# A change to a kernel

A Trainium2 kernel in Tile. Each change is traced through the code before it is run; then its result is given, and at the end why.

## The inputs

From the reference program:

~~~python
kernel_name = 'mk_flamingo_gated_d2_seqx_r4_b9f3e1'
~~~

The reference program's inputs, by name, type and shape:

~~~text
x: float32 [32, 112, 256]
ctx_512: float32 [32, 375, 128]
g_xattn: float32 [2]
g_ffn: float32 [2]
L0_xattn_Wq: float32 [256, 256]
L0_xattn_bq: float32 [256]
L0_xattn_Wk: float32 [128, 256]
L0_xattn_bk: float32 [256]
L0_xattn_Wv: float32 [128, 256]
L0_xattn_bv: float32 [256]
L0_xattn_Wo: float32 [256, 256]
L0_xattn_bo: float32 [256]
L0_ffn_wf: float32 [256, 256]
L0_ffn_uf: float32 [256, 256]
L0_ffn_bf: float32 [256]
L0_ffn_wi: float32 [256, 256]
L0_ffn_ui: float32 [256, 256]
L0_ffn_bi: float32 [256]
L0_ffn_wc: float32 [256, 256]
L0_ffn_uc: float32 [256, 256]
L0_ffn_bc: float32 [256]
L0_ffn_wo: float32 [256, 256]
L0_ffn_uo: float32 [256, 256]
L0_ffn_bo: float32 [256]
L0_ffn_in_c: float32 [256]
L1_xattn_Wq: float32 [256, 1024]
L1_xattn_Wk: float32 [128, 1024]
L1_xattn_Wv: float32 [128, 1024]
L1_xattn_Wo: float32 [1024, 256]
L1_xattn_bo: float32 [256]
L1_ffn_centroids: float32 [64, 256]
L1_ffn_expert_biases: float32 [64]
L1_ffn_Ws_up: float32 [256, 128]
L1_ffn_Ws_down: float32 [128, 256]
L1_ffn_W_up: float32 [64, 256, 128]
L1_ffn_W_down: float32 [64, 128, 256]
~~~

## The kernel

This version passes the check below. Parts that the changes do not touch are left out, as marked.

~~~python
from contextlib import ExitStack
import concourse.bass as bass
import concourse.tile as tile
from concourse import mybir
# ... lines 5 to 10 stand in the diff
PSUM = bass.MemoryType.PSUM
DRAM = bass.MemoryType.DRAM
B, S, D = 32, 112, 256
LKV, DC = 375, 128
NH = 16
KC, NKC = 125, 3
G = 4
NG = B // G
# ... lines 19 to 26 stand in the diff
R_BO0, R_BOF, R_BO1, R_EB, R_G = 0, 256, 512, 768, 832
NROW = 836
@with_exitstack
def flamingo_kernel(ctx: ExitStack, tc: tile.TileContext, a: dict, out: bass.AP):
    nc = tc.nc
    const = ctx.enter_context(tc.tile_pool(name="const", bufs=1))
    ident = const.tile([128, 128], F32, tag="ident", name="ident")
    make_identity(nc, ident)
    eps = const.tile([S, 1], F32, tag="eps", name="eps")
    nc.gpsimd.memset(eps, EPS)
    cols = const.tile([128, 14], F32, tag="cols", name="cols")
    nc.sync.dma_start(cols, a["cols"])
    rows = const.tile([S, NROW], F32, tag="rows", name="rows")
    nc.sync.dma_start(rows, a["rows"].partition_broadcast(S))
# ... lines 41 to 49 stand in the diff
        nc.vector.bn_aggr(stats[:, b, :], st)
    def inverse_std(tag):
        sd = small.tile([S, B], F32, tag="sd", name=f"sd_{tag}", bufs=1)
        nc.scalar.activation(sd, stats[:, :, 1], AF.Sqrt, bias=eps)
# ... lines 54 to 61 stand in the diff
                xn[:, j, :], xs[g][:, j, :], stats[:, b, 0:1], rstd[:, b : b + 1],
# ... lines 63 to 69 stand in the diff
                )
            nc.vector.tensor_copy(dst[:, c, :], pt)
    def add_gated(b, branch, gate):
        xb = xs[b // G][:, b % G, :]
        nc.vector.scalar_tensor_tensor(xb, branch, tg[:, gate : gate + 1], xb, ALU.mult, ALU.add)
        row_stats(b)
    def softmax_group(pools, tag, score):
        p = pools["p"].tile([S, G, LKV], F32, tag="p", name=f"p_{tag}")
        nmax = small.tile([S, 4], F32, tag="nmax", name=f"nmax_{tag}")
        tot = small.tile([S, 4], F32, tag="tot", name=f"tot_{tag}")
        for h in range(2):
            ps = pools["ps_s"].tile([S, 2, 512], F32, tag="s", name=f"ps_{tag}_{h}")
            for i in range(2):
                score(2 * h + i, ps[:, i, :LKV])
            nc.vector.tensor_reduce(
                nmax[:, 2 * h : 2 * h + 2], ps[:, :, :LKV], AX.X, ALU.max, negate=True
            )
            for i in range(2):
                j = 2 * h + i
                nc.scalar.activation(
                    p[:, j, :], ps[:, i, :LKV], AF.Exp,
                    bias=nmax[:, j : j + 1], accum_out=tot[:, j : j + 1],
                )
        inv = small.tile([S, 4], F32, tag="inv", name=f"inv_{tag}")
        nc.vector.reciprocal(inv, tot)
        for j in range(4):
            nc.vector.tensor_scalar(p[:, j, :], p[:, j, :], inv[:, j : j + 1], None, ALU.mult)
        return p
    def transposed_group(pools, tag, p, n):
        pT = pools["p"].tile([KC, NKC, 4 * S], F32, tag="pT", name=f"pT_{tag}")
        for kc in range(NKC):
            pt = pools["ps_t"].tile([KC, 4 * S], F32, tag="t", name=f"pt_{tag}_{kc}")
            for j in range(4):
                nc.tensor.transpose(
                    pt[:, j * S : (j + 1) * S], p[:, j, kc * KC : (kc + 1) * KC], ident[:S, :S]
                )
            if (n + kc) % 2:
                nc.scalar.copy(pT[:, kc, :], pt)
            else:
                nc.vector.tensor_copy(pT[:, kc, :], pt)
        return pT
    def output_rows(pools, tag, b, oT, w, nchunk, bias, gate):
        po = pools["ps_m"].tile([S, D], F32, tag="mm", name=f"po_{tag}_{b}")
        for c in range(nchunk):
            nc.tensor.matmul(
                po, oT[:, c, :], w[:, c, :], start=(c == 0), stop=(c == nchunk - 1)
            )
        t = work.tile([S, D], F32, tag="t", name=f"to_{tag}_{b}")
        nc.vector.tensor_tensor(t, po, rows[:, bias : bias + D], ALU.add)
        add_gated(b, t, gate)
    def run_attention(first, second):
        held = None
        for b in range(B):
            for g in range(4):
                p = first(b, g)
                if held is not None:
# ... lines 126 to 131 stand in the diff
        with ExitStack() as ph:
            wp = ph.enter_context(tc.tile_pool(name="w0", bufs=1))
            wq = wp.tile([128, 2, D], F32, tag="wq", name="wq0")
            wk = wp.tile([DC, D], F32, tag="wk", name="wk0")
            wv = wp.tile([DC, 2 * D], F32, tag="wv", name="wv0")
            wo = wp.tile([128, 2, D], F32, tag="wo", name="wo0")
            for g in range(NG):
                nc.sync.dma_start(
                    xs[g], a["x"][g * G : (g + 1) * G].rearrange("b s d -> s b d")
                )
                if g == 0:
                    nc.sync.dma_start(wq, a["wq0"].rearrange("(c p) m -> p c m", p=128))
                    nc.sync.dma_start(wk, a["wk0"])
                    nc.sync.dma_start(cts[0], a["ctxT"][:, 0:G, :])
                    nc.sync.dma_start(wv, a["wv0"])
                    nc.sync.dma_start(wo, a["wo0"].rearrange("(c p) m -> p c m", p=128))
            for g in range(1, NG):
                nc.sync.dma_start(cts[g], a["ctxT"][:, g * G : (g + 1) * G, :])
            par = wp.tile([128, 2], F32, tag="par", name="par")
            nc.vector.tensor_reduce(
                par, ident.rearrange("p (a r j) -> p r a j", r=2, j=16), AX.XY, ALU.add
            )
            nc.vector.tensor_scalar(par, par, 0.25, None, ALU.mult)
            pools = {
                "p": ph.enter_context(tc.tile_pool(name="p0", bufs=2)),
                "kv": ph.enter_context(tc.tile_pool(name="kv0", bufs=2)),
                "ps_s": ph.enter_context(tc.tile_pool(name="ps_s0", bufs=2, space=PSUM)),
                "ps_t": ph.enter_context(tc.tile_pool(name="ps_t0", bufs=2, space=PSUM)),
                "ps_m": ph.enter_context(tc.tile_pool(name="ps_m0", bufs=2, space=PSUM)),
            }
            kvp, ps_m = pools["kv"], pools["ps_m"]
            for b in range(B):
                row_stats(b)
            rstd = inverse_std("a0")
            live = {}
            def queries0(g):
                xT = kvp.tile([128, 2, GT], F32, tag="xT", name=f"xTa_{g}", bufs=1)
                normed_T(g, rstd, xT, ps_m, "a0")
                qm = kvp.tile([128, 2, 2, GT], F32, tag="qm", name=f"qm_{g}")
                for c in range(2):
                    pq = ps_m.tile([128, GT], F32, tag="mm", name=f"pq0_{g}_{c}")
                    for k in range(2):
                        nc.tensor.matmul(
                            pq, wq[:, k, c * 128 : (c + 1) * 128], xT[:, k, :],
                            start=(k == 0), stop=(k == 1),
                        )
                    for r in range(2):
                        nc.vector.tensor_scalar(
                            qm[:, c, r, :], pq, cols[:, C_BQ + c : C_BQ + c + 1],
                            par[:, r : r + 1], ALU.add, ALU.mult,
                        )
                live["q"] = qm
            def keys0(b):
                ct = cts[b // G][:, b % G, :]
                kT = kvp.tile([128, 2, LKV], F32, tag="kT", name=f"kT0_{b}")
                for c in range(2):
                    pk = ps_m.tile([128, LKV], F32, tag="mm", name=f"pk0_{b}_{c}")
# ... lines 189 to 194 left out
                v = kvp.tile([KC, NKC, 2 * D], F32, tag="v", name=f"v0_{b}")
                for kc in range(NKC):
                    pv = ps_m.tile([KC, 2 * D], F32, tag="mm", name=f"pv0_{b}_{kc}")
                    nc.tensor.matmul(
                        pv, ct[:, kc * KC : (kc + 1) * KC], wv, start=True, stop=True
                    )
                    nc.scalar.copy(v[:, kc, :], pv)
                oT = kvp.tile([128, 2, S], F32, tag="oT", name=f"oT0_{b}")
                live[b] = (kT, v, oT)
            def first0(b, g):
                if g == 0:
                    if b % G == 0:
                        queries0(b // G)
                    keys0(b)
                kT, qm, j0 = live[b][0], live["q"], (b % G) * S
                def score(j, dst):
                    h = 4 * g + j
                    c, r0 = h // 8, 32 * (h // 2 % 4)
                    nc.tensor.matmul(
                        dst, qm[r0 : r0 + 32, c, h % 2, j0 : j0 + S], kT[r0 : r0 + 32, c, :],
                        start=True, stop=True,
                    )
                return softmax_group(pools, f"a0_{b}_{g}", score)
            def second0(b, g, p):
                _, v, oT = live[b]
                pT = transposed_group(pools, f"a0_{b}_{g}", p, g)
                po = ps_m.tile([128, S], F32, tag="mm", name=f"pav0_{b}_{g}")
                c, base = g // 2, 64 * (g % 2)
                for i in range(2):
                    dst = po[base + 32 * i : base + 32 * i + 32, :]
                    for r in range(2):
                        j = 2 * i + r
                        h = 4 * g + j
                        for kc in range(NKC):
                            nc.tensor.matmul(
                                dst, v[:, kc, 32 * h : 32 * h + 32],
# ... lines 231 to 233 left out
                nc.vector.tensor_scalar(
                    oT[base : base + 64, c, :], po[base : base + 64, :],
                    cols[base : base + 64, C_BV + c : C_BV + c + 1], None, ALU.add,
                )
                if g == 3:
                    output_rows(pools, "a0", b, oT, wo, 2, R_BO0, 0)
                    del live[b]
            run_attention(first0, second0)
        with ExitStack() as ph:
            wp = ph.enter_context(tc.tile_pool(name="wr", bufs=1))
            wg = wp.tile([128, 2, 3 * D], F32, tag="wg", name="wg")
            ug = wp.tile([128, 2, 3 * D], F32, tag="ug", name="ug")
            wot = wp.tile([128, 2, D], F32, tag="wot", name="wot")
            uot = wp.tile([128, 2, D], F32, tag="uot", name="uot")
            for dst, name in ((wg, "wg"), (ug, "ug"), (wot, "wot"), (uot, "uot")):
                nc.sync.dma_start(dst, a[name].rearrange("(c p) m -> p c m", p=128))
            rp = ph.enter_context(tc.tile_pool(name="r", bufs=2))
            ps_g = ph.enter_context(tc.tile_pool(name="ps_g", bufs=2, space=PSUM))
            ps_m = ph.enter_context(tc.tile_pool(name="ps_mr", bufs=2, space=PSUM))
            rstd = inverse_std("r")
            xTs = []
            def norm_r(g):
                xT = wp.tile([128, 2, GT], F32, tag=f"xT{g}", name=f"xTr_{g}")
                normed_T(g, rstd, xT, ps_m, "r")
                xTs.append(xT)
            def from_x(t):
                ps = []
                for q in range(3):
                    pg = ps_g.tile([128, 2, S], F32, tag=f"g{q}", name=f"pg{q}_{t}")
                    for m in range(2):
                        for k in range(2):
                            nc.tensor.matmul(
                                pg[:, m, :], wg[:, k, q * D + m * 128 : q * D + m * 128 + 128],
                                xTs[t // G][:, k, (t % G) * S : (t % G + 1) * S],
                                start=(m == 0 and k == 0), stop=False, skip_group_check=True,
                            )
                    ps.append(pg)
                return ps
            cT = rp.tile([128, 2, S], F32, tag="c", name="c_init")
            nc.vector.tensor_copy(
                cT, cols[:, C_INC : C_INC + 2].unsqueeze(2).to_broadcast([128, 2, S])
# ... lines 275 to 277 left out
            for t in range(B):
                if t % G == 0 and t // G + 1 < NG:
                    norm_r(t // G + 1)
                gates = []
                for q in range(3):
                    for m in range(2):
                        for k in range(2):
                            nc.tensor.matmul(
                                ps[q][:, m, :],
                                ug[:, k, q * D + m * 128 : q * D + m * 128 + 128], cT[:, k, :],
                                start=False, stop=(m == 1 and k == 1), skip_group_check=True,
                            )
                    gt = rp.tile([128, 2, S], F32, tag=f"gate{q}", name=f"gate{q}_{t}")
                    for m in range(2):
                        nc.scalar.activation(
                            gt[:, m, :], ps[q][:, m, :], AF.Tanh if q == 0 else AF.Sigmoid,
                            bias=cols[:, C_BG + 2 * q + m : C_BG + 2 * q + m + 1],
                        )
                    gates.append(gt)
                if t + 1 < B:
                    ps = from_x(t + 1)
                tanh_g, sig_i, sig_f = gates
                nc.vector.tensor_tensor(tanh_g, tanh_g, sig_i, ALU.mult)
                nc.vector.tensor_tensor(sig_f, sig_f, cT, ALU.mult)
                cT = rp.tile([128, 2, S], F32, tag="c", name=f"c_{t}")
                nc.vector.tensor_tensor(cT, tanh_g, sig_f, ALU.add)
            pc = ps_m.tile([S, D], F32, tag="mm", name="pc")
            for k in range(2):
                nc.tensor.matmul(pc, cT[:, k, :], uot[:, k, :], start=(k == 0), stop=(k == 1))
            cterm = rp.tile([S, D], F32, tag="cterm", name="cterm", bufs=1)
            nc.vector.tensor_tensor(cterm, pc, rows[:, R_BOF : R_BOF + D], ALU.add)
            for t in range(B):
                po = ps_m.tile([S, D], F32, tag="mm", name=f"ph_{t}")
                for k in range(2):
                    nc.tensor.matmul(
                        po, xTs[t // G][:, k, (t % G) * S : (t % G + 1) * S], wot[:, k, :],
                        start=(k == 0), stop=(k == 1),
                    )
                h = work.tile([S, D], F32, tag="t", name=f"h_{t}")
                nc.vector.tensor_tensor(h, po, cterm, ALU.add)
                nc.scalar.activation(h, h, AF.Tanh)
                add_gated(t, h, 2)
        with ExitStack() as ph:
            wp = ph.enter_context(tc.tile_pool(name="w1", bufs=1))
            wq = wp.tile([128, 2, INNER], F32, tag="wq", name="wq1")
            wk = wp.tile([DC, INNER], F32, tag="wk", name="wk1")
            wv = wp.tile([DC, INNER], F32, tag="wv", name="wv1")
            wo = wp.tile([128, 8, D], F32, tag="wo", name="wo1")
            nc.sync.dma_start(wq, a["wq1"].rearrange("(c p) m -> p c m", p=128))
            nc.sync.dma_start(wk, a["wk1"])
            nc.sync.dma_start(wv, a["wv1"])
            nc.sync.dma_start(wo, a["wo1"].rearrange("(c p) m -> p c m", p=128))
            pools = {
                "p": ph.enter_context(tc.tile_pool(name="p1", bufs=2)),
                "kv": ph.enter_context(tc.tile_pool(name="kv1", bufs=2)),
                "ps_s": ph.enter_context(tc.tile_pool(name="ps_s1", bufs=2, space=PSUM)),
                "ps_t": ph.enter_context(tc.tile_pool(name="ps_t1", bufs=2, space=PSUM)),
# ... lines 335 to 340 stand in the diff
                if b % G == 0:
                    xT = kvp.tile([128, 2, GT], F32, tag="xT", name=f"xTb_{b}")
                    normed_T(b // G, rstd, xT, ps_m, "a1")
                    live["x"] = xT
                xT, t0 = live["x"], (b % G) * S
                qT = kvp.tile([128, 8, 2 * S], F32, tag="qT", name=f"qT1_{b}")
                for c in range(8):
                    pq = ps_m.tile([128, 2 * S], F32, tag="mm", name=f"pq1_{b}_{c}")
                    for k in range(2):
                        nc.tensor.matmul(
                            pq, wq[:, k, c * 128 : (c + 1) * 128], xT[:, k, t0 : t0 + 2 * S],
                            start=(k == 0), stop=(k == 1),
                        )
                    nc.vector.tensor_scalar(qT[:, c, :], pq, 0.125, None, ALU.mult)
                live["q"] = qT
            def first1(b, g):
                if g == 0:
                    if b % 2 == 0:
                        queries1(b)
                    live[b] = kvp.tile([128, 8, S], F32, tag="oT", name=f"oT1_{b}")
                ct = cts[b // G][:, b % G, :]
                kT = kvp.tile([128, 2, LKV], F32, tag="kT", name=f"kT1_{b}_{g}")
                for i in range(2):
                    c = 2 * g + i
                    pk = ps_m.tile([128, LKV], F32, tag="mm", name=f"pk1_{b}_{c}")
                    nc.tensor.matmul(
                        pk, wk[:, c * 128 : (c + 1) * 128], ct, start=True, stop=True
                    )
                    nc.scalar.copy(kT[:, i, :], pk)
                v = kvp.tile([KC, NKC, 256], F32, tag="v", name=f"v1_{b}_{g}")
                for kc in range(NKC):
                    pv = ps_m.tile([KC, 256], F32, tag="mm", name=f"pv1_{b}_{g}_{kc}")
                    nc.tensor.matmul(
                        pv, ct[:, kc * KC : (kc + 1) * KC], wv[:, g * 256 : (g + 1) * 256],
                        start=True, stop=True,
                    )
                    if kc == 1:
                        nc.vector.tensor_copy(v[:, kc, :], pv)
                    else:
                        nc.scalar.copy(v[:, kc, :], pv)
                qT, j0 = live["q"], (b % 2) * S
                def score(j, dst):
                    i, r0 = j // 2, 64 * (j % 2)
                    nc.tensor.matmul(
                        dst, qT[r0 : r0 + 64, 2 * g + i, j0 : j0 + S], kT[r0 : r0 + 64, i, :],
                        start=True, stop=True,
                    )
                return v, softmax_group(pools, f"a1_{b}_{g}", score)
            def second1(b, g, vp):
                v, p = vp
                pT = transposed_group(pools, f"a1_{b}_{g}", p, g)
                oT = live[b]
                po = ps_m.tile([128, 2, S], F32, tag="mm", name=f"pav1_{b}_{g}")
                for j in range(4):
                    r0 = 64 * (j % 2)
                    for kc in range(NKC):
                        nc.tensor.matmul(
                            po[r0 : r0 + 64, j // 2, :], v[:, kc, 64 * j : 64 * j + 64],
                            pT[:, kc, j * S : (j + 1) * S],
                            start=(kc == 0), stop=(kc == NKC - 1),
                        )
                nc.vector.tensor_copy(oT[:, 2 * g : 2 * g + 2, :], po)
# ... lines 403 to 523 stand in the diff
    from concourse.bass_utils import run_bass_kernel_spmd as run
    i = {k: np.asarray(v) for k, v in inputs.items()}
    def col(*names):
        return [i[n].reshape(2, 128).T for n in names]
    wv = i["L0_xattn_Wv"].reshape(DC, NH // 2, 2, 16)
    wv0 = np.zeros((DC, NH // 2, 2, 2, 16), np.float32)
    wv0[:, :, 0, 0] = wv[:, :, 0]
    wv0[:, :, 1, 1] = wv[:, :, 1]
    arrays = {
        "x": i["x"],
        "ctxT": i["ctx_512"].transpose(2, 0, 1),
        "cols": np.concatenate(
            col("L0_xattn_bq", "L0_xattn_bk", "L0_xattn_bv", "L0_ffn_in_c",
                "L0_ffn_bc", "L0_ffn_bi", "L0_ffn_bf"), 1),
        "rows": np.concatenate(
            [i[n] for n in ("L0_xattn_bo", "L0_ffn_bo", "L1_xattn_bo",
                            "L1_ffn_expert_biases", "g_xattn", "g_ffn")]),
        "wq0": i["L0_xattn_Wq"],
        "wk0": i["L0_xattn_Wk"],
        "wv0": wv0.reshape(DC, 2 * D),
        "wo0": i["L0_xattn_Wo"],
        "wg": np.concatenate([i["L0_ffn_wc"].T, i["L0_ffn_wi"].T, i["L0_ffn_wf"].T], 1),
        "ug": np.concatenate([i["L0_ffn_uc"].T, i["L0_ffn_ui"].T, i["L0_ffn_uf"].T], 1),
        "wot": i["L0_ffn_wo"].T,
        "uot": i["L0_ffn_uo"].T,
        "wq1": i["L1_xattn_Wq"],
        "wk1": i["L1_xattn_Wk"],
        "wv1": i["L1_xattn_Wv"],
        "wo1": i["L1_xattn_Wo"],
        "centT": i["L1_ffn_centroids"].T,
        "ws_up": i["L1_ffn_Ws_up"],
        "ws_down": i["L1_ffn_Ws_down"],
        "w_up": i["L1_ffn_W_up"].reshape(E, 2, 128, F).transpose(2, 0, 1, 3),
        "w_down": i["L1_ffn_W_down"].transpose(1, 0, 2),
    }
    arrays = {f"in_{k}": np.ascontiguousarray(v) for k, v in arrays.items()}
    nc = bacc.Bacc("TRN2", target_bir_lowering=False, num_devices=1)
    aps = {
        k[3:]: nc.dram_tensor(k, v.shape, mybir.dt.from_np(v.dtype), kind="ExternalInput").ap()
        for k, v in arrays.items()
    }
    out = nc.dram_tensor("out", (B, S, D), F32, kind="ExternalOutput").ap()
    with tile.TileContext(nc) as tc:
        flamingo_kernel(tc, aps, out)
    return run(nc, [arrays], core_ids=[0]).results[0]["out"]
~~~

## The check

Each version is built for the chip and then run in the instruction-level simulator with its race detector on. The run must end, and the outputs must be finite and agree with the reference within bounds. A version can fail by a data race, a semaphore race, a deadlock, NaN or inf, wrong values, a read of memory that it has not written, or a refusal by the build. The simulator fills memory that was never written with NaN and refuses most reads of bytes that still belong to an earlier tile. Tile gives a tile its slot at its first write; tiles of one tag take their slots in the order in which the code first writes them, while other ready work may be reordered; a deadlock over slots is found when the kernel is built.

## Change 1, to the kernel above

~~~diff
--- before.py
+++ after.py
@@ -5,6 +5,8 @@
 from concourse._compat import with_exitstack
 from concourse.masks import make_identity
 F32 = mybir.dt.float32
+BF16 = mybir.dt.bfloat16
+I32 = mybir.dt.int32
 AF = mybir.ActivationFunctionType
 ALU = mybir.AluOpType
 AX = mybir.AxisListType
@@ -19,8 +21,12 @@
 GT = G * S
 INNER = 1024
 E, F, TOPK = 64, 128, 8
-EC = 4
-CB = 2
+NT = B * S
+NBLK = (NT * TOPK + 127 * E) // 128
+NBLK += NBLK % 2
+EW = 2 * F + D
+P_SLOT, P_W, P_DST, PW = D, D + 8, D + 16, D + 24
+NOWHERE = 1.0e6
 EPS = 1e-5
 REPLACED = -3.0e38
 C_BQ, C_BK, C_BV, C_INC, C_BG = 0, 2, 4, 6, 8
@@ -41,9 +47,54 @@
     tg = const.tile([S, 4], F32, tag="tg", name="tg")
     nc.scalar.activation(tg, rows[:, R_G : R_G + 4], AF.Tanh)
     stats = const.tile([S, B, 2], F32, tag="stats", name="stats")
+    ones = const.tile([128, 128], F32, tag="ones", name="ones")
+    nc.gpsimd.memset(ones, 1.0)
+    ones16 = const.tile([S, S], BF16, tag="ones16", name="ones16")
+    nc.gpsimd.memset(ones16, 1.0)
+    earlier = const.tile([S, S], F32, tag="earlier", name="earlier")
+    nc.gpsimd.affine_select(
+        earlier, ones[:S, :S], [[1, S]], ALU.is_gt, 0.0, base=0, channel_multiplier=-1
+    )
+    earlier16 = const.tile([S, S], BF16, tag="earlier16", name="earlier16")
+    nc.vector.tensor_copy(earlier16, earlier)
+    count = const.tile([128, NBLK], I32, tag="count", name="count")
+    nc.gpsimd.iota(count, [[128, NBLK]], base=0, channel_multiplier=0)
+    steps = const.tile([128, NBLK], F32, tag="steps", name="steps")
+    nc.vector.tensor_copy(steps, count)
+    e_row32 = const.tile([S, E], I32, tag="e_row32", name="e_row32")
+    nc.gpsimd.iota(e_row32, [[NT, E]], base=1, channel_multiplier=0)
+    e_row = const.tile([S, E], F32, tag="e_row", name="e_row")
+    nc.vector.tensor_copy(e_row, e_row32)
+    e_col32 = const.tile([128, 1], I32, tag="e_col32", name="e_col32")
+    nc.gpsimd.iota(e_col32, [[0, 1]], base=0, channel_multiplier=1)
+    e_col = const.tile([128, 1], F32, tag="e_col", name="e_col")
+    nc.vector.tensor_copy(e_col, e_col32)
+    place32 = const.tile([S, G, TOPK], I32, tag="place32", name="place32")
+    nc.gpsimd.iota(place32, [[S * TOPK, G], [1, TOPK]], base=0, channel_multiplier=TOPK)
+    place = const.tile([S, G, TOPK], F32, tag="place", name="place")
+    nc.vector.tensor_copy(place, place32)
+    seen = const.tile([S, B + 1, E], BF16, tag="seen", name="seen")
+    nc.vector.memset(seen[:, 0, :], 0.0)
+    half = const.tile([S, G], F32, tag="half", name="half")
+    nc.gpsimd.memset(half, -0.5)
+    cent = const.tile([128, 2, E], F32, tag="cent", name="cent")
+    nc.sync.dma_start(cent, a["centT"].rearrange("(c p) e -> p c e", p=128))
+    dram = ctx.enter_context(tc.tile_pool(name="dram", bufs=1, space=DRAM))
+    xrows = dram.tile([E * NT, PW], F32, tag="xrows", name="xrows")
+    yrows = dram.tile([NT * TOPK, D], F32, tag="yrows", name="yrows")
+    blank = const.tile([128, PW], F32, tag="blank", name="blank")
+    nc.gpsimd.memset(blank, 0.0)
+    nc.gpsimd.dma_start(
+        xrows.rearrange("(e r) c -> r e c", e=E)[:128],
+        blank.unsqueeze(1).to_broadcast([128, E, PW]),
+    )
+    def disjoint(group, ins):
+        tc.declare_no_dep(ins.ins, group=group, reason="other rows")
+        tc.add_to_no_dep_group(group, ins.ins)
     xs = [const.tile([S, G, D], F32, tag=f"x{g}", name=f"x{g}") for g in range(NG)]
-    work = ctx.enter_context(tc.tile_pool(name="work", bufs=2))
     small = ctx.enter_context(tc.tile_pool(name="small", bufs=4))
+    attention = ExitStack()
+    work = attention.enter_context(tc.tile_pool(name="work", bufs=2))
     def row_stats(b):
         st = small.tile([S, 6], F32, tag="bn", name=f"bn_{b}")
         nc.vector.bn_stats(st, xs[b // G][:, b % G, :])
@@ -54,8 +105,8 @@
         rstd = small.tile([S, B], F32, tag="rstd", name=f"rstd_{tag}", bufs=2)
         nc.vector.reciprocal(rstd, sd)
         return rstd
-    def normed_T(g, rstd, dst, psum, tag):
-        xn = work.tile([S, G, D], F32, tag="xn", name=f"xn_{tag}_{g}")
+    def normed_T(g, rstd, dst, psum, tag, pool=None, ptag="mm"):
+        xn = (pool or work).tile([S, G, D], F32, tag="xn", name=f"xn_{tag}_{g}")
         for j in range(G):
             b = g * G + j
             nc.vector.tensor_scalar(
@@ -63,7 +114,7 @@
                 ALU.subtract, ALU.mult,
             )
         for c in range(2):
-            pt = psum.tile([128, GT], F32, tag="mm", name=f"ptx_{tag}_{g}_{c}")
+            pt = psum.tile([128, GT], F32, tag=ptag, name=f"ptx_{tag}_{g}_{c}")
             for j in range(G):
                 nc.tensor.transpose(
                     pt[:, j * S : (j + 1) * S], xn[:, j, c * 128 : (c + 1) * 128], ident[:S, :S]
@@ -126,6 +177,91 @@
                     second(*held)
                 held = (b, g, p)
         second(*held)
+    def route(g, pool, psum):
+        t0 = g * G
+        rs = small.tile([S, G], F32, tag="rs", name=f"rs_{g}")
+        nc.gpsimd.tensor_scalar(rs, stats[:, t0 : t0 + G, 1], EPS, None, ALU.add)
+        nc.gpsimd.tensor_tensor(rs, rs, half, ALU.pow)
+        row = pool.tile([S, G, PW], F32, tag="row", name=f"row_{g}")
+        for j in range(G):
+            nc.vector.tensor_scalar(
+                row[:, j, :D], xs[g][:, j, :], stats[:, t0 + j, 0:1], rs[:, j : j + 1],
+                ALU.subtract, ALU.mult,
+            )
+        xT = pool.tile([128, 2, GT], F32, tag="xTr", name=f"xTr_{g}", bufs=1)
+        for c in range(2):
+            pt = psum.tile([128, GT], F32, tag="mm", name=f"ptr_{g}_{c}")
+            for j in range(G):
+                nc.tensor.transpose(
+                    pt[:, j * S : (j + 1) * S], row[:, j, c * 128 : (c + 1) * 128], ident[:S, :S]
+                )
+            nc.vector.tensor_copy(xT[:, c, :], pt)
+        pa = psum.tile([S, G, E], F32, tag="mm", name=f"pa_{g}")
+        for j in range(G):
+            for k in range(2):
+                nc.tensor.matmul(
+                    pa[:, j, :], xT[:, k, j * S : (j + 1) * S], cent[:, k, :],
+                    start=(k == 0), stop=(k == 1),
+                )
+        def mat(name, dtype=F32):
+            return pool.tile([S, G, E], dtype, tag=name, name=f"{name}_{g}", bufs=1)
+        w, biased, rest, chosen, slot = (
+            mat("w"), mat("biased"), mat("rest"), mat("chosen", BF16), mat("slot")
+        )
+        nc.scalar.activation(w, pa, AF.Exp, scale=-1.0)
+        nc.vector.tensor_tensor(
+            biased, pa, rows[:, R_EB : R_EB + E].unsqueeze(1).to_broadcast([S, G, E]), ALU.add
+        )
+        nc.vector.tensor_scalar(w, w, 1.0, None, ALU.add)
+        nc.vector.reciprocal(w, w)
+        top = small.tile([S, G, TOPK], F32, tag="top", name=f"top_{g}")
+        for j in range(G):
+            nc.vector.max(top[:, j, :], biased[:, j, :])
+            nc.vector.match_replace(rest[:, j, :], top[:, j, :], biased[:, j, :], REPLACED)
+        nc.vector.tensor_tensor(chosen, rest, biased, ALU.not_equal)
+        nc.vector.tensor_tensor(w, w, chosen, ALU.mult)
+        tot = small.tile([S, G], F32, tag="wtot", name=f"wtot_{g}")
+        nc.vector.tensor_reduce(tot, w, AX.X, ALU.add)
+        nc.vector.tensor_scalar(tot, tot, 1e-8, None, ALU.add)
+        nc.vector.reciprocal(tot, tot)
+        nc.vector.tensor_tensor(w, w, tot.unsqueeze(2).to_broadcast([S, G, E]), ALU.mult)
+        pr = psum.tile([S, G, E], F32, tag="mm", name=f"pr_{g}")
+        for j in range(G):
+            nc.gpsimd.tensor_tensor(
+                seen[:, t0 + j + 1, :], seen[:, t0 + j, :], chosen[:, j, :], ALU.add
+            )
+            nc.tensor.matmul(pr[:, j, :], earlier16, chosen[:, j, :], start=True, stop=False)
+            nc.tensor.matmul(pr[:, j, :], ones16, seen[:, t0 + j, :], start=False, stop=True)
+        nc.vector.tensor_tensor(
+            slot, pr, e_row.unsqueeze(1).to_broadcast([S, G, E]), ALU.add
+        )
+        nc.vector.tensor_tensor(slot, slot, chosen, ALU.mult)
+        slots = small.tile([S, G, TOPK], F32, tag="slots", name=f"slots_{g}")
+        for j in range(G):
+            nc.vector.max(slots[:, j, :], slot[:, j, :])
+            pick = pool.tile([S, TOPK, E], F32, tag="pick", name=f"pick_{g}_{j}")
+            nc.vector.tensor_tensor(
+                pick, slot[:, j, :].unsqueeze(1).to_broadcast([S, TOPK, E]),
+                slots[:, j, :].unsqueeze(2).to_broadcast([S, TOPK, E]), ALU.is_equal,
+            )
+            nc.vector.tensor_tensor(
+                pick, pick, w[:, j, :].unsqueeze(1).to_broadcast([S, TOPK, E]), ALU.mult
+            )
+            nc.vector.tensor_reduce(row[:, j, P_W : P_W + 8], pick, AX.X, ALU.add)
+        nc.vector.tensor_scalar(row[:, :, P_SLOT : P_SLOT + 8], slots, -1.0, None, ALU.add)
+        nc.vector.tensor_scalar(
+            row[:, :, P_DST : P_DST + 8], place, float(g * GT * TOPK), None, ALU.add
+        )
+        at = small.tile([S, G, TOPK], I32, tag="at", name=f"at_{g}")
+        nc.vector.tensor_scalar(at, slots, -1.0, None, ALU.add)
+        for j in range(G):
+            for k in range(TOPK):
+                disjoint("xrows", nc.gpsimd.indirect_dma_start(
+                    out=xrows[:, :],
+                    out_offset=bass.IndirectOffsetOnAxis(ap=at[:, j, k : k + 1], axis=0),
+                    in_=row[:, j, :], in_offset=None,
+                    bounds_check=E * NT - 1, oob_is_err=False,
+                ))
     with ExitStack() as att:
         cpool = att.enter_context(tc.tile_pool(name="ctxT", bufs=1))
         cts = [cpool.tile([DC, G, LKV], F32, tag=f"c{g}", name=f"c{g}") for g in range(NG)]
@@ -335,6 +471,7 @@
                 "ps_m": ph.enter_context(tc.tile_pool(name="ps_m1", bufs=2, space=PSUM)),
             }
             kvp, ps_m = pools["kv"], pools["ps_m"]
+            rtp = ph.enter_context(tc.tile_pool(name="route", bufs=1))
             rstd = inverse_std("a1")
             live = {}
             def queries1(b):
@@ -403,121 +540,223 @@
                 if g == 3:
                     output_rows(pools, "a1", b, oT, wo, 8, R_BO1, 1)
                     del live[b]
+                    if b % G == G - 1:
+                        route(b // G, rtp, ps_m)
             run_attention(first1, second1)
-    wp = ctx.enter_context(tc.tile_pool(name="we", bufs=1))
-    cent = wp.tile([128, 2, E], F32, tag="cent", name="cent")
+    attention.close()
+    moe = ExitStack()
+    wp = moe.enter_context(tc.tile_pool(name="we", bufs=1))
     su = wp.tile([128, 2, F], F32, tag="su", name="su")
     sdn = wp.tile([F, D], F32, tag="sdn", name="sdn")
-    nc.sync.dma_start(cent, a["centT"].rearrange("(c p) e -> p c e", p=128))
     nc.sync.dma_start(su, a["ws_up"].rearrange("(c p) f -> p c f", p=128))
     nc.sync.dma_start(sdn, a["ws_down"])
-    ups, downs = [], []
-    for i in range(E // EC):
-        u = wp.tile([128, EC, 2, F], F32, tag=f"u{i}", name=f"u{i}")
-        d = wp.tile([F, EC, D], F32, tag=f"d{i}", name=f"d{i}")
-        nc.scalar.dma_start(u, a["w_up"][:, i * EC : (i + 1) * EC])
-        nc.scalar.dma_start(d, a["w_down"][:, i * EC : (i + 1) * EC])
-        ups.append(u)
-        downs.append(d)
-    ep = ctx.enter_context(tc.tile_pool(name="e", bufs=2))
-    dram = ctx.enter_context(tc.tile_pool(name="cw", bufs=2, space=DRAM))
-    ps_y = ctx.enter_context(tc.tile_pool(name="ps_y", bufs=2, space=PSUM))
-    ps_u = ctx.enter_context(tc.tile_pool(name="ps_u", bufs=2, space=PSUM))
-    ps_m = ctx.enter_context(tc.tile_pool(name="ps_me", bufs=2, space=PSUM))
+    wall = wp.tile([128, E * EW], F32, tag="wall", name="wall")
+    w_of = wall.rearrange("p (e c) -> p e c", c=EW)
+    for i in range(0, E, 8):
+        nc.scalar.dma_start(
+            w_of[:, i : i + 8, : 2 * F], a["w_up"][:, i : i + 8].rearrange("p e k f -> p e (k f)")
+        )
+        nc.scalar.dma_start(w_of[:, i : i + 8, 2 * F :], a["w_down"][:, i : i + 8])
+    ps_x = moe.enter_context(tc.tile_pool(name="ps_x", bufs=2, space=PSUM))
+    ps_h = moe.enter_context(tc.tile_pool(name="ps_h", bufs=2, space=PSUM))
+    ps_v = moe.enter_context(tc.tile_pool(name="ps_v", bufs=2, space=PSUM))
+    ps_y = moe.enter_context(tc.tile_pool(name="ps_y", bufs=2, space=PSUM))
+    w_at = wp.tile([128, NBLK], I32, tag="w_at", name="w_at")
+    x_at = wp.tile([128, NBLK], I32, tag="x_at", name="x_at")
+    first = wp.tile([128, NBLK], F32, tag="first", name="first")
+    nowhere = wp.tile([128, NBLK], F32, tag="nowhere", name="nowhere")
+    tables = ExitStack()
+    ep = tables.enter_context(tc.tile_pool(name="tables", bufs=1))
+    pc = ps_x.tile([E, 1], F32, tag="x", name="pc_n")
+    nc.tensor.matmul(pc, seen[:, B, :], ones16[:, 0:1], start=True, stop=True)
+    n_e = ep.tile([E, 1], F32, tag="n_e", name="n_e")
+    nc.vector.tensor_copy(n_e, pc)
+    above = ep.tile([E, NT // 128], F32, tag="above", name="above", bufs=1)
+    nc.vector.tensor_scalar(above, steps[:E, : NT // 128], n_e, None, ALU.is_lt)
+    blocks = ep.tile([E, 1], F32, tag="blocks", name="blocks", bufs=1)
+    nc.vector.tensor_reduce(blocks, above, AX.X, ALU.add)
+    pb = ps_x.tile([E, 1], F32, tag="x", name="pb_before")
+    nc.tensor.matmul(pb, earlier[:E, :E], blocks, start=True, stop=True)
+    before = ep.tile([E, 2], F32, tag="before", name="before", bufs=1)
+    nc.vector.tensor_copy(before[:, 0:1], pb)
+    nc.vector.tensor_tensor(before[:, 1:2], before[:, 0:1], blocks, ALU.add)
+    nc.vector.tensor_scalar(before, before, 128.0, None, ALU.mult)
+    is_e = ep.tile([E, NBLK], F32, tag="is_e", name="is_e", bufs=1)
+    past = ep.tile([E, NBLK], F32, tag="past", name="past", bufs=1)
+    nc.vector.tensor_scalar(is_e, steps[:E], before[:, 0:1], None, ALU.is_ge)
+    nc.vector.tensor_scalar(past, steps[:E], before[:, 1:2], None, ALU.is_ge)
+    nc.vector.tensor_tensor(is_e, is_e, past, ALU.subtract)
+    base = ep.tile([E, 4], F32, tag="base", name="base")
+    nc.vector.tensor_scalar(base[:, 0:1], e_col[:E], float(EW), None, ALU.mult)
+    nc.vector.tensor_scalar(base[:, 1:2], e_col[:E], float(NT), None, ALU.mult)
+    nc.vector.tensor_copy(base[:, 2:3], before[:, 0:1])
+    nc.vector.tensor_copy(base[:, 3:4], n_e)
+    of = []
+    for i in range(4):
+        wide = ep.tile([E, 128], F32, tag=f"wide{i}", name=f"wide_{i}")
+        nc.vector.tensor_scalar(wide, ones[:E], base[:, i : i + 1], None, ALU.mult)
+        pg = ps_x.tile([128, NBLK], F32, tag="x", name=f"pg_{i}")
+        nc.tensor.matmul(pg, wide, is_e, start=True, stop=True)
+        if i == 0:
+            nc.vector.tensor_copy(w_at, pg)
+        else:
+            t = ep.tile([128, NBLK], F32, tag=f"of{i}", name=f"of_{i}")
+            nc.vector.tensor_copy(t, pg)
+            of.append(t)
+    region, start, n_of = of
+    nc.vector.tensor_tensor(start, steps, start, ALU.subtract)
+    nc.vector.tensor_scalar(first, n_of, -128.0, None, ALU.add)
+    nc.vector.tensor_tensor(first, first, start, ALU.min)
+    nc.vector.tensor_scalar(first, first, 0.0, None, ALU.max)
+    pos = ep.tile([128, NBLK], F32, tag="pos", name="pos")
+    nc.vector.tensor_scalar(pos, first, e_col, None, ALU.add)
+    nc.vector.tensor_tensor(first, first, region, ALU.add)
+    nc.vector.tensor_copy(x_at, first)
+    nc.vector.tensor_scalar(first, first, e_col, None, ALU.add)
+    nc.vector.tensor_tensor(start, pos, start, ALU.is_lt)
+    nc.vector.tensor_tensor(nowhere, pos, n_of, ALU.is_ge)
+    nc.vector.tensor_tensor(nowhere, nowhere, start, ALU.max)
+    nc.vector.tensor_scalar(nowhere, nowhere, NOWHERE + 1, -1.0, ALU.mult, ALU.add)
+    tables.close()
+    shared = ExitStack()
+    ep = shared.enter_context(tc.tile_pool(name="shared", bufs=2))
     rstd = inverse_std("e")
-    def route(g):
-        xT = ep.tile([128, 2, GT], F32, tag="xT", name=f"xTe_{g}")
-        normed_T(g, rstd, xT, ps_m, "e")
-        pa = ps_m.tile([S, G, E], F32, tag="mm", name=f"pa_{g}")
-        for j in range(G):
+    for g in range(NG):
+        xT = ep.tile([128, 2, GT], F32, tag="xT", name=f"xTe_{g}", bufs=1)
+        normed_T(g, rstd, xT, ps_x, "e", ep, "x")
+        pu = ps_h.tile([F, GT], F32, tag="h", name=f"pu_{g}")
+        for k in range(2):
+            nc.tensor.matmul(pu, su[:, k, :], xT[:, k, :], start=(k == 0), stop=(k == 1))
+        h = ep.tile([F, GT], F32, tag="hs", name=f"hs_{g}")
+        nc.scalar.activation(h, pu, AF.Sigmoid)
+        nc.vector.tensor_tensor(h, pu, h, ALU.mult)
+        for j in range(0, G, 2):
+            po = ps_y.tile([S, 2, D], F32, tag="y", name=f"pos_{g}_{j}")
+            for i in range(2):
+                nc.tensor.matmul(
+                    po[:, i, :], h[:, (j + i) * S : (j + i + 1) * S], sdn, start=True, stop=True
+                )
+            xb = xs[g][:, j : j + 2, :]
+            nc.vector.scalar_tensor_tensor(xb, po, tg[:, 3:4], xb, ALU.mult, ALU.add)
+    shared.close()
+    ep = moe.enter_context(tc.tile_pool(name="blocks", bufs=2))
+    live = {}
+    def rows_in(n):
+        x = ep.tile([128, 2, PW], F32, tag="xblk", name=f"xblk_{n}", bufs=3)
+        for i in range(2):
+            at = nc.sync.value_load(
+                x_at[0:1, 2 * n + i : 2 * n + i + 1], min_val=0, max_val=E * NT - 128
+            )
+            nc.sync.dma_start(x[:, i, :], xrows[bass.ds(at, 128), :])
+        mine = small.tile([128, 2, 8], F32, tag="mine", name=f"mine_{n}")
+        nc.vector.tensor_tensor(
+            mine, x[:, :, P_SLOT : P_SLOT + 8],
+            first[:, 2 * n : 2 * n + 2].unsqueeze(2).to_broadcast([128, 2, 8]), ALU.is_equal,
+        )
+        both = small.tile([128, 2, 2, 8], F32, tag="both", name=f"both_{n}")
+        nc.vector.tensor_tensor(
+            both, x[:, :, P_W : P_W + 16].rearrange("p i (a k) -> p i a k", k=8),
+            mine.unsqueeze(2).to_broadcast([128, 2, 2, 8]), ALU.mult,
+        )
+        own = small.tile([128, 2, 2], F32, tag="own", name=f"own_{n}")
+        nc.vector.tensor_reduce(own, both, AX.X, ALU.add)
+        dst = small.tile([128, 2], F32, tag="dst", name=f"dst_{n}")
+        nc.vector.tensor_tensor(dst, own[:, :, 1], nowhere[:, 2 * n : 2 * n + 2], ALU.max)
+        dst32 = small.tile([128, 2], I32, tag="dst32", name=f"dst32_{n}")
+        nc.vector.tensor_scalar(dst32, dst, NOWHERE, None, ALU.min)
+        live[n] = [x, own, dst32]
+    def turned(n):
+        x = live[n][0]
+        px = ps_x.tile([128, 2, 2, 128], F32, tag="x", name=f"px_{n}")
+        for i in range(2):
+            for k in range(2):
+                nc.tensor.transpose(px[:, i, k, :], x[:, i, k * 128 : (k + 1) * 128], ident)
+        xT = ep.tile([128, 2, 2, 128], F32, tag="xbT", name=f"xbT_{n}")
+        nc.scalar.copy(xT, px)
+        live[n].append(xT)
+    def up(n):
+        own, xT = live[n][1], live[n][3]
+        ph = ps_h.tile([128, 2, F], F32, tag="h", name=f"ph_{n}")
+        ats = []
+        for i in range(2):
+            at = nc.tensor.value_load(
+                w_at[0:1, 2 * n + i : 2 * n + i + 1], min_val=0, max_val=(E - 1) * EW
+            )
+            ats.append(at)
             for k in range(2):
                 nc.tensor.matmul(
-                    pa[:, j, :], xT[:, k, j * S : (j + 1) * S], cent[:, k, :],
+                    ph[:, i, :], xT[:, i, k, :], wall[:, bass.ds(at + k * F, F)],
                     start=(k == 0), stop=(k == 1),
                 )
-        biased = ep.tile([S, G, E], F32, tag="biased", name=f"biased_{g}", bufs=1)
-        rest = ep.tile([S, G, E], F32, tag="rest", name=f"rest_{g}", bufs=1)
-        w = ep.tile([S, G, E], F32, tag="w", name=f"w_{g}", bufs=1)
-        nc.scalar.activation(w, pa, AF.Sigmoid)
-        for j in range(G):
-            nc.vector.tensor_tensor(biased[:, j, :], pa[:, j, :], rows[:, R_EB : R_EB + E], ALU.add)
-        for j in range(G):
-            top = small.tile([S, TOPK], F32, tag="top", name=f"top_{g}_{j}")
-            nc.vector.max(top, biased[:, j, :])
-            nc.vector.match_replace(rest[:, j, :], top, biased[:, j, :], REPLACED)
-        nc.vector.tensor_tensor(rest, rest, biased, ALU.not_equal)
-        nc.vector.tensor_tensor(w, w, rest, ALU.mult)
-        tot = small.tile([S, G], F32, tag="wtot", name=f"wtot_{g}")
-        nc.vector.tensor_reduce(tot, w, AX.X, ALU.add)
-        nc.vector.tensor_scalar(tot, tot, 1e-8, None, ALU.add)
-        nc.vector.reciprocal(tot, tot)
-        pw = ps_m.tile([E, GT], F32, tag="mm", name=f"pw_{g}")
-        for j in range(G):
-            nc.vector.tensor_scalar(w[:, j, :], w[:, j, :], tot[:, j : j + 1], None, ALU.mult)
-            nc.tensor.transpose(pw[:, j * S : (j + 1) * S], w[:, j, :], ident[:S, :S])
-        wT = ep.tile([E, GT], F32, tag="wT", name=f"wT_{g}", bufs=1)
-        nc.vector.tensor_copy(wT, pw)
-        cw = dram.tile([E, GT], F32, tag="cw", name=f"cw_{g}")
-        nc.sync.dma_start(cw, wT)
-        return xT, cw
-    def token_weights(g, cw, e):
-        t = ep.tile([128, CB, GT], F32, tag="cwb", name=f"cwb_{g}_{e}")
-        nc.sync.dma_start(t, cw[e : e + CB, :].partition_broadcast(128))
-        return t
-    def expert_up(g, e, xT, weights):
-        w = su if e == E else ups[e // EC][:, e % EC]
-        pu = ps_u.tile([F, GT], F32, tag="u", name=f"pu_{g}_{e}")
-        for k in range(2):
-            nc.tensor.matmul(pu, w[:, k, :], xT[:, k, :], start=(k == 0), stop=(k == 1))
-        h = ep.tile([F, GT], F32, tag="h", name=f"h_{g}_{e}", bufs=3)
-        nc.scalar.activation(h, pu, AF.Sigmoid)
-        nc.vector.tensor_tensor(h, pu, h, ALU.mult)
-        if weights is not None:
-            nc.vector.tensor_tensor(h, h, weights[:, e % CB, :], ALU.mult)
-        return h
-    def expert_down(e, h, ys, first, last):
-        w = sdn if e == E else downs[e // EC][:, e % EC]
-        for c in range(2):
-            nc.tensor.matmul(ys[c], w[:, c * 128 : (c + 1) * 128], h, start=first, stop=last)
-    def finish(g, ys):
-        yT = ep.tile([128, 2, GT], F32, tag="yT", name=f"yT_{g}", bufs=1)
-        for c in range(2):
-            nc.vector.tensor_copy(yT[:, c, :], ys[c])
-        for j in range(G):
-            po = ps_m.tile([S, D], F32, tag="mm", name=f"poe_{g}_{j}")
-            for c in range(2):
-                nc.tensor.transpose(
-                    po[:, c * 128 : (c + 1) * 128], yT[:, c, j * S : (j + 1) * S], ident
-                )
-            xb = xs[g][:, j, :]
-            nc.vector.scalar_tensor_tensor(xb, po, tg[:, 3:4], xb, ALU.mult, ALU.add)
-        nc.gpsimd.dma_start(
-            out[g * G : (g + 1) * G].rearrange("b s d -> s b d"), xs[g]
+        s = ep.tile([128, 2, F], F32, tag="s", name=f"s_{n}")
+        nc.scalar.activation(s, ph, AF.Sigmoid)
+        h = ep.tile([128, 2, F], F32, tag="h", name=f"h_{n}")
+        for i in range(2):
+            nc.vector.scalar_tensor_tensor(
+                h[:, i, :], ph[:, i, :], own[:, i, 0:1], s[:, i, :], ALU.mult, ALU.mult
+            )
+        live[n] += [h, ats]
+    def hidden_turned(n):
+        h = live[n][4]
+        pv = ps_v.tile([F, 2, 128], F32, tag="v", name=f"pv_{n}")
+        for i in range(2):
+            nc.tensor.transpose(pv[:, i, :], h[:, i, :], ident)
+        hT = ep.tile([F, 2, 128], F32, tag="hT", name=f"hT_{n}")
+        nc.vector.tensor_copy(hT, pv)
+        live[n].append(hT)
+    def down(n):
+        _, _, dst32, _, _, ats, hT = live.pop(n)
+        py = ps_y.tile([128, 2, D], F32, tag="y", name=f"py_{n}")
+        for i in range(2):
+            nc.tensor.matmul(
+                py[:, i, :], hT[:, i, :], wall[:, bass.ds(ats[i] + 2 * F, D)],
+                start=True, stop=True,
+            )
+        y = ep.tile([128, 2, D], F32, tag="yblk", name=f"yblk_{n}", bufs=3)
+        if n % 2:
+            nc.scalar.copy(y, py)
+        else:
+            nc.vector.tensor_copy(y, py)
+        for i in range(2):
+            disjoint("yrows", nc.gpsimd.indirect_dma_start(
+                out=yrows[:, :],
+                out_offset=bass.IndirectOffsetOnAxis(ap=dst32[:, i : i + 1], axis=0),
+                in_=y[:, i, :], in_offset=None,
+                bounds_check=NT * TOPK - 1, oob_is_err=False,
+            ))
+    N = NBLK // 2
+    order = ExitStack()
+    order.enter_context(tc.manual_schedule(engines={nc.tensor.engine, nc.sync.engine}))
+    for n in range(N + 3):
+        if n == 0:
+            rows_in(0)
+            rows_in(1)
+        if n + 2 < N:
+            rows_in(n + 2)
+        if n < N:
+            turned(n)
+        if 0 <= n - 1 < N:
+            up(n - 1)
+        if 0 <= n - 2 < N:
+            hidden_turned(n - 2)
+        if 0 <= n - 3 < N:
+            down(n - 3)
+    order.close()
+    moe.close()
+    ep = ctx.enter_context(tc.tile_pool(name="sum", bufs=3))
+    for b in range(B):
+        y = ep.tile([S, TOPK, D], F32, tag="y8", name=f"y8_{b}")
+        nc.sync.dma_start(
+            y, yrows[b * S * TOPK : (b + 1) * S * TOPK, :].rearrange("(p k) d -> p k d", k=TOPK)
         )
-    order = [E, *range(E)]
-    routed = route(0)
-    done = None
-    for g in range(NG):
-        xT, cw = routed
-        ys = [ps_y.tile([128, GT], F32, tag=f"y{c}", name=f"y{c}_{g}") for c in range(2)]
-        held, weights = None, None
-        coming = token_weights(g, cw, 0)
-        for n, e in enumerate(order):
-            if e < E and e % CB == 0:
-                weights = coming
-                if e + CB < E:
-                    coming = token_weights(g, cw, e + CB)
-            h = expert_up(g, e, xT, None if e == E else weights)
-            if held is not None:
-                expert_down(*held, ys, n == 1, False)
-            held = (e, h)
-            if n == 4 and done is not None:
-                finish(*done)
-            if n == 32 and g + 1 < NG:
-                routed = route(g + 1)
-        expert_down(*held, ys, False, True)
-        done = (g, ys)
-    finish(*done)
+        nc.vector.tensor_tensor(y[:, 0:4], y[:, 0:4], y[:, 4:8], ALU.add)
+        nc.vector.tensor_tensor(y[:, 0:2], y[:, 0:2], y[:, 2:4], ALU.add)
+        nc.vector.tensor_tensor(y[:, 0], y[:, 0], y[:, 1], ALU.add)
+        xb = xs[b // G][:, b % G, :]
+        nc.vector.scalar_tensor_tensor(xb, y[:, 0], tg[:, 3:4], xb, ALU.mult, ALU.add)
+        if b % G == G - 1:
+            g = b // G
+            nc.scalar.dma_start(out[g * G : (g + 1) * G].rearrange("b s d -> s b d"), xs[g])
 def kernel(**inputs):
     import numpy as np
     import concourse.bacc as bacc
~~~

### Trace

1. Hunks, in order.
- Names BF16, I32; constants NT=3584, NBLK, EW=512, PW=280, NOWHERE; EC and CB go.
- Constants: `ones`, `ones16`, `earlier`, `earlier16`, `steps`, `e_row`, `e_col`, `place`, `seen`, `half`, `cent`, `blank`; DRAM tiles `xrows`, `yrows`; helper `disjoint`; `work` moves to the `attention` stack.
- `normed_T` gains a pool and a PSUM tag.
- `route` is new: ranks, slots, scatters into `xrows`. Pool `route` is added in phase 1, with calls from `second1`.
- The dense expert loop goes; weights become `wall`, then tables, the shared expert, 288 blocks in pairs, and a gather-and-sum.

2. NBLK: (28672 + 8128)//128 = 287, made even as 288. Blocks needed are the sum of ceil(n_e/128), at most floor(36800/128) = 287. No expert row is lost for want of a block.

3. Does SBUF fit in phase 1? In bytes, padded to 32. const: the small tiles give 14688 (rows 3360, seen 4224, count and steps 2304, blank 1120 among them), plus xs 32768, 47456. small: 3840. work: 2·(4096+1024)=10240. cts: 8·6016=48128. w1: 24576. p1: 2·(6016+5376)=22784. kv1: 2·(3584+7168+3584+3008+3072)=40832. route: row 4480, xTr 3584, four matrices 4096, chosen 512, pick 2048, 14720. Total 212576 against about 212,800 (224 KiB − 16 KiB, about 208 KiB, is the usable size the Trainium skill's SBUF page gives). It fits with about 250 bytes.

4. Expert phase: 47456+3840=51296; `we` 1024+1024+131072+4608=137728; together 189024, leaving about 23,800. Fits by about 700. PSUM: four pools of two one-bank tiles; px is 2·2·128·4=2048 bytes, pg 1152, py 2048. Eight banks exactly. Phase 1 gains no PSUM tag, since `route` uses "mm".

5. Are ranks right? `earlier` keeps 1 where column − partition > 0, so the first `pr` matmul counts chosen tokens at lower s in the same batch. `seen[:, t0+j]` holds per-partition counts of earlier batches, at most 32, exact in bf16; the `ones16` product sums them. Each j opens with start=True and closes before the next, so clearing bank bits harms no open group. `seen[:,0]` is memset; `seen[:,j+1]` is written before its next reader.

6. Slots: `e_row` is e·3584+1, so chosen entries are nonzero, distinct and below 2^24; `max` returns exactly eight. `pick` sums one weight each. `place` for b, s, k is b·896+8s+k, at g=7 up to 28671. Row columns 0–255, 256–263, 264–271, 272–279 all have a writer, so no unwritten byte is scattered. Within one scatter, k fixed, each token has its own row; indices do not repeat, which the Trainium skill's DMA page requires.

7. Are unwritten `xrows` read? `blank` fills the first 128 rows per expert. For n=50: one block, first = max(min(−78, 0), 0) = 0, rows 0–127 are blank or scattered. For n=200: block 1 has offset 128, first=min(72,128)=72, rows 72–199 written. Rows 72–127 have pos < start, so `nowhere` becomes 1·1000001−1 = 1e6 and the scatter skips them by bounds. For a spare block all `of` sums are 0: first 0, pos ≥ 0, everything nowhere. Closed.

8. Row matching: `first` ends as region + offset + p, and P_SLOT is slots−1, the same number. A blank row has P_SLOT 0, which equals `first` in expert 0 row 0, but its weights are zero; `nowhere` wins through max. Valid rows take max(dst, −1)=dst. Every (token, k) is written once, so all 28672 `yrows` rows exist before the sum.

9. Indices: x_at max 63·3584+3456=229248, equal to `E * NT - 128`. w_at max 32256; plus 2F and D ends at 32768, the width of `wall`. `pg` is a one-hot product in fp32, so single terms survive.

10. Does the pipeline deadlock? xblk, 3 slots: trip 0 takes rows 0,1,2; trip 1 needs block 0 released, done by `turned(0)` and the `mine`/`both` reads. `dst32`, 4 slots: block 4 is traced in trip 2, but block 0's scatter is in trip 3. The write of `dst32_4` is on VectorE, not in the manual set {tensor, sync}; it can be deferred while h and hT work goes on. Nothing leading to `down(0)` needs `dst32_4`: x slots are freed by `both`, not by dst32. Middle trip 70: dst32_72 waits for the scatter of 68 in trip 71, the same shape. Last trips have no `rows_in`. PE order is consistent: hT(n) follows pv(n), and py(n) frees py(n−2).

11. Operand legality: `both` is three free dims, [8,2],[0,2],[1,8] on the broadcast side. `h` takes one PSUM tensor, `ph`, with `s` in SBUF. GpSimd's compute in `route` touches only SBUF: stats, rs, half, seen, chosen. `dst32` min at 1e6 is exact. The Trainium skill does not say whether `pow` runs on GpSimd; no printed line refuses it.

12. Ordering on DRAM: `disjoint` removes dependencies only among scatters of one group; the blank fill and the reads are outside it, so they should stay ordered. Whether the tracker retains every group member for the later reader is not printed. Actual addresses among scatters are distinct.

13. Names and stacks: `ep`, `first`, `live` are bound before their closures run. Pools close in nesting order: att, attention, tables, shared, blocks with moe. Tile names `xTr_`, `ph_`, `h_` recur from the recurrent phase; tags and pools differ, and no line makes that a fault.

14. Values: 1/(1+exp(−x)) is the sigmoid; weights are normalised before `pick`; silu times weight precedes the linear down matmul; gate 3 applies to shared and routed parts separately. Same sum.

15. Weighing: no fault followed to an end. Riskiest access is the dynamic `xrows[bass.ds(at, 128), :]` read after undepended scatters; it closes by the `blank` fill, `first` clamp and the group covering only scatters. The residual risks are the tight SBUF sum and builder handling of the group. A pass is forecast.

Verdict before the run: it passes the check (chance of passing: 73 in 100).

### Result

The version passed the check. It also gave the right result on a Trainium2 chip.

## Why change 1 passed

A near version produced NaN or inf:

~~~text
NonfiniteError: xrows_104 has 20720 nan elements, 57.8125%
~~~

From that version to this one (the hunks that bear on the fault; one other is left out):

~~~diff
--- before.py
+++ after.py
@@ -81,6 +81,12 @@
     nc.sync.dma_start(cent, a["centT"].rearrange("(c p) e -> p c e", p=128))
     dram = ctx.enter_context(tc.tile_pool(name="dram", bufs=1, space=DRAM))
-    xrows = dram.tile([E * NT + 128, PW], F32, tag="xrows", name="xrows")
+    xrows = dram.tile([E * NT, PW], F32, tag="xrows", name="xrows")
     yrows = dram.tile([NT * TOPK, D], F32, tag="yrows", name="yrows")
+    blank = const.tile([128, PW], F32, tag="blank", name="blank")
+    nc.gpsimd.memset(blank, 0.0)
+    nc.gpsimd.dma_start(
+        xrows.rearrange("(e r) c -> r e c", e=E)[:128],
+        blank.unsqueeze(1).to_broadcast([128, E, PW]),
+    )
     def disjoint(group, ins):
         tc.declare_no_dep(ins.ins, group=group, reason="other rows")
@@ -581,12 +587,12 @@
     nc.vector.tensor_scalar(past, steps[:E], before[:, 1:2], None, ALU.is_ge)
     nc.vector.tensor_tensor(is_e, is_e, past, ALU.subtract)
-    base = ep.tile([E, 3], F32, tag="base", name="base", bufs=1)
+    base = ep.tile([E, 4], F32, tag="base", name="base")
     nc.vector.tensor_scalar(base[:, 0:1], e_col[:E], float(EW), None, ALU.mult)
-    nc.vector.scalar_tensor_tensor(
-        base[:, 1:2], e_col[:E], float(NT), before[:, 0:1], ALU.mult, ALU.subtract
-    )
-    nc.vector.tensor_tensor(base[:, 2:3], n_e, before[:, 0:1], ALU.add)
-    for i in range(3):
-        wide = ep.tile([E, 128], F32, tag="wide", name=f"wide_{i}", bufs=1)
+    nc.vector.tensor_scalar(base[:, 1:2], e_col[:E], float(NT), None, ALU.mult)
+    nc.vector.tensor_copy(base[:, 2:3], before[:, 0:1])
+    nc.vector.tensor_copy(base[:, 3:4], n_e)
+    of = []
+    for i in range(4):
+        wide = ep.tile([E, 128], F32, tag=f"wide{i}", name=f"wide_{i}")
         nc.vector.tensor_scalar(wide, ones[:E], base[:, i : i + 1], None, ALU.mult)
         pg = ps_x.tile([128, NBLK], F32, tag="x", name=f"pg_{i}")
@@ -594,12 +600,22 @@
         if i == 0:
             nc.vector.tensor_copy(w_at, pg)
-        elif i == 1:
-            nc.vector.tensor_tensor(first, pg, steps, ALU.add)
-            nc.vector.tensor_copy(x_at, first)
-            nc.vector.tensor_scalar(first, first, e_col, None, ALU.add)
         else:
-            nc.vector.tensor_tensor(nowhere, pg, steps, ALU.subtract)
-            nc.vector.tensor_scalar(nowhere, nowhere, e_col, None, ALU.is_le)
-            nc.vector.tensor_scalar(nowhere, nowhere, NOWHERE + 1, -1.0, ALU.mult, ALU.add)
+            t = ep.tile([128, NBLK], F32, tag=f"of{i}", name=f"of_{i}")
+            nc.vector.tensor_copy(t, pg)
+            of.append(t)
+    region, start, n_of = of
+    nc.vector.tensor_tensor(start, steps, start, ALU.subtract)
+    nc.vector.tensor_scalar(first, n_of, -128.0, None, ALU.add)
+    nc.vector.tensor_tensor(first, first, start, ALU.min)
+    nc.vector.tensor_scalar(first, first, 0.0, None, ALU.max)
+    pos = ep.tile([128, NBLK], F32, tag="pos", name="pos")
+    nc.vector.tensor_scalar(pos, first, e_col, None, ALU.add)
+    nc.vector.tensor_tensor(first, first, region, ALU.add)
+    nc.vector.tensor_copy(x_at, first)
+    nc.vector.tensor_scalar(first, first, e_col, None, ALU.add)
+    nc.vector.tensor_tensor(start, pos, start, ALU.is_lt)
+    nc.vector.tensor_tensor(nowhere, pos, n_of, ALU.is_ge)
+    nc.vector.tensor_tensor(nowhere, nowhere, start, ALU.max)
+    nc.vector.tensor_scalar(nowhere, nowhere, NOWHERE + 1, -1.0, ALU.mult, ALU.add)
     tables.close()
     shared = ExitStack()
@@ -630,5 +646,5 @@
         for i in range(2):
             at = nc.sync.value_load(
-                x_at[0:1, 2 * n + i : 2 * n + i + 1], min_val=0, max_val=E * NT
+                x_at[0:1, 2 * n + i : 2 * n + i + 1], min_val=0, max_val=E * NT - 128
             )
             nc.sync.dma_start(x[:, i, :], xrows[bass.ds(at, 128), :])
~~~

The riskiest access is `xrows[bass.ds(at, 128), :]`, which always takes 128 rows although an expert rarely fills its last block. Two things keep it on written bytes.

An expert with fewer than 128 rows starts at row 0 of its region. There the new `blank` fill covers rows 0–127 of every expert. For a larger count, `first` becomes min(n−128, block start), not below 0, so the last window moves back and ends at the last written row. The repeated rows are dropped: `start` is set where `pos` is below the block start, and `nowhere` then sends the scatter out of bounds.

The near version has neither. Its `first` is `pg` plus `steps`, the plain block start, and `xrows` has no fill, only 128 spare rows at the end. Its message fits: 20720 of 35840 elements (57.8125%) are NaN, that is 74 of the 128 rows of 280 columns, so 54 were written. Which expert's block it was is not printed.

The check's statement decides it: memory never written holds NaN. What stale HBM would do there on a chip is not run.

The trace in hindsight. Step 7 decided it, with n=50 for the `blank` fill and n=200 for the moved window; step 8 added that `nowhere` wins for rows that are not the block's own. Step 10 words one thing backwards: py(n) does not free py(n−2); it takes the slot that the copy of py(n−2) into `yblk` frees. Recounted: the SBUF sums with about 250 and 700 bytes left, 287 blocks made 288, 229248 as the last window start, 32768 as the end of the last weight slice, and the 35840-element read.

Doubts left open and settled by the pass: `pow` on GpSimd builds (step 11), and keeping the scatters ordered before later reads despite `disjoint` raised no race (step 12). The chip run gave the right result too. Step 12 rested on tracker behaviour that is not printed.

To carry over. When a kernel reads fixed 128-row blocks from a region filled by data-dependent scatters, try a count below 128 and one that is not a multiple of 128. Name the writer of every row read, and the line that drops rows a moved window reads twice.
